# A change to a kernel

A Trainium2 kernel in Tile for eight cores. Each change is traced through the code before it is run; then its result is given, and at the end why.

## The inputs

From the reference program:

~~~python
kernel_name = 'mk_decoder_postln_d1_seqx_r4_b8bfa3'
~~~

The reference program's inputs, by name, type and shape, before any split over the cores:

~~~text
x: bfloat16 [4, 512, 256]
ctx_1024: bfloat16 [4, 512, 256]
L0_attn_w_q: bfloat16 [256, 256]
L0_attn_w_k: bfloat16 [256, 256]
L0_attn_w_v: bfloat16 [256, 256]
L0_attn_w_o: bfloat16 [256, 256]
L0_xattn_w_sim: bfloat16 [768]
L0_xattn_b_sim: bfloat16 [1]
L0_xattn_W_qv: bfloat16 [1024, 256]
L0_xattn_b_qv: bfloat16 [256]
L0_ffn_router_w: bfloat16 [160, 256]
L0_ffn_expert_bias: bfloat16 [160]
L0_ffn_w_gate: bfloat16 [160, 128, 256]
L0_ffn_w_down: bfloat16 [160, 256, 128]
L0_ffn_w_gate_shared: bfloat16 [128, 256]
L0_ffn_w_down_shared: bfloat16 [256, 128]
~~~

## The kernel

This version passes the check below. Lines that stand in the diff are not repeated here, as marked.

~~~python
from concourse import bass, mybir
F32 = mybir.dt.float32
BF = mybir.dt.bfloat16
AF = mybir.ActivationFunctionType
OP = mybir.AluOpType
# ... lines 6 to 11 stand in the diff
        "ctx_1024": (("core_a", "core_b"), None, None),
    }
def kernel(tc, ins, outs):
    nc = tc.nc
    out = outs[0]
    x = ins["x"]
    ctx = ins["ctx_1024"]
    pid = nc.partition_id()
    half = pid % 2
    with (
        tc.tile_pool(name="const", bufs=1) as const,
# ... lines 23 to 29 stand in the diff
    ):
        def big():
# ... lines 32 to 67 stand in the diff
            out=ident[:], in_=ident[:], compare_op=OP.not_equal, fill=1.0,
            base=0, pattern=[[-1, P]], channel_multiplier=1,
# ... lines 70 to 107 stand in the diff
                    nc.tensor.matmul(
                        pk[:, gi * 512:(gi + 1) * 512],
# ... lines 110 to 129 stand in the diff
                nc.tensor.matmul(
                    pv[:, kt * 256:(kt + 1) * 256], lhsT=xT[:, kk, kt * P:(kt + 1) * P],
                    rhs=wvT[:, kk, :], start=(kk == 0), stop=(kk == 1),
                )
# ... lines 134 to 195 stand in the diff
            pov = po[qt][:, 0:272].rearrange("p (h e) -> p h e", e=17)
            nc.vector.reciprocal(rs[:], pov[:, :, 16])
            nc.vector.tensor_tensor(
                out=oc[:, qt, :].rearrange("p (h e) -> p h e", e=16), in0=pov[:, :, 0:16],
# ... lines 200 to 236 stand in the diff
        for kk in range(2):
# ... lines 238 to 263 stand in the diff
        nc.vector.tensor_reduce(
            out=nmr[:], in_=psim[:].rearrange("p (a b) -> p a b", a=2), axis=AX.X, op=OP.max, negate=True,
        )
# ... lines 267 to 272 stand in the diff
            nc.scalar.activation(A[:], psim[:, it * 512:(it + 1) * 512], AF.Exp, bias=nmr[:, it:it + 1], accum_out=rsum[:])
# ... lines 274 to 308 stand in the diff
        nc.vector.tensor_tensor(out=gm[:], in0=pr[:, 0, 257:258], in1=pr[:, 1, 257:258], op=OP.max)
        wgt = work.tile([1, 2], F32, name="wgt")
# ... lines 311 to 400 stand in the diff
        py = [acc() for _ in range(2)]
        def gate(ps_, col, gw, kkw):
            for kk in range(2):
                nc.tensor.matmul(ps_[:, col:col + 256], lhsT=gw(kk), rhs=x2T[:, kk, :], start=(kk == 0), stop=(kk == 1))
        pgs = big()
        gate(pgs, 0, lambda kk: wgsT[:, kk, :], None)
        hs = hp.tile([P, 256], BF, name="hs")
        nc.scalar.activation(hs[:], pgs[:, 0:256], AF.Silu)
# ... lines 409 to 428 stand in the diff
            )
            for q4 in range(2):
                pgt = big()
                for ei in range(4):
                    el = q4 * 4 + ei
                    gate(pgt, ei * 256, lambda kk: gT[:, kk, el * P:(el + 1) * P], None)
                hsil = hp.tile([P, 1024], BF, name="hsil")
                nc.scalar.activation(hsil[:], pgt[:], AF.Silu)
                hw = hp.tile([P, 1024], BF, name="hw")
                nc.vector.tensor_tensor(out=hw[:], in0=hsil[:], in1=cbr[:, q4 * 1024:(q4 + 1) * 1024], op=OP.mult)
                for ei in range(4):
                    el = q4 * 4 + ei
                    last = ch == NCH - 1 and el == 7
                    for it in range(2):
                        nc.tensor.matmul(
                            py[it][:, 0:256], lhsT=hw[:, ei * 256 + it * P:ei * 256 + (it + 1) * P],
# ... lines 445 to 454 stand in the diff
            inc = cc.remote_dma_broadcast_einops(
                yall[:], yb[:].rearrange("p a b -> p (a b)"), remote_sem=recv, repeat="R p f -> S p R f",
            )
            cc.wait_inc(recv, inc, acquire=[yall[:]])
        ov = out.rearrange("b (f t p) d -> p (b f) t d", f=2, p=P)
        for r2 in range(2):
            nc.sync.dma_start(
                out=ov[:, 4 * r2:4 * r2 + 4], in_=yall[:, 4 * r2:4 * r2 + 4, :].rearrange("p r (t d) -> p r t d", t=2),
            )
~~~

## The check

Each version is built for the chip and then run in the instruction-level simulator with its race detector on. The run must end, and the outputs must be finite and agree with the reference within bounds. A version can fail by a data race, a semaphore race, a deadlock, NaN or inf, wrong values, a read of memory that it has not written, or a refusal by the build. The simulator fills memory that was never written with NaN and refuses most reads of bytes that still belong to an earlier tile. Tile gives a tile its slot at its first write; tiles of one tag take their slots in the order in which the code first writes them, while other ready work may be reordered; a deadlock over slots is found when the kernel is built. The race detector takes semaphore waits and drains, with what follows from them, as order. Queue order serves between TensorE's matmuls and transposes, except in the row-tile case below; on another engine it does not order a compute instruction's write after an earlier compute instruction's read, whatever the distance. It also counts as data races, when nothing orders them, two engines on one PSUM bank and 32-partition quadrant, reads included; two matmuls from different row tiles of one tiling mode into one bank and quadrant; and two Pool instructions in which different Q7 cores both read or both write the same 16 partitions, the cores being counted from each operand's start partition. A wait on an engine's compute instruction covers its earlier compute instructions. Most reads of SBUF or PSUM bytes last written under another tensor's name are refused, padding included.

## Change 1, to the kernel above

~~~diff
--- before.py
+++ after.py
@@ -6,6 +6,7 @@
 AX = mybir.AxisListType
 P = 128
 NE = 160
+EARLY = 9
 def input_shard_spec():
     return {
         "x": (("core_a", "core_b"), None, None),
@@ -23,7 +24,7 @@
         tc.tile_pool(name="acts", bufs=1) as acts,
         tc.tile_pool(name="work", bufs=2) as work,
         tc.tile_pool(name="wts", bufs=10) as wts,
-        tc.tile_pool(name="hp", bufs=3) as hp,
+        tc.tile_pool(name="hp", bufs=2) as hp,
         tc.tile_pool(name="dram", bufs=1, space=bass.MemoryType.DRAM) as dram,
         tc.tile_pool(name="psS", bufs=3, space=bass.MemoryType.PSUM) as psS,
         tc.tile_pool(name="psA", bufs=2, space=bass.MemoryType.PSUM) as psA,
@@ -32,36 +33,31 @@
             return psS.tile([P, 1024], F32, name="big")
         def acc():
             return psA.tile([P, 512], F32, name="acc")
-        xT = acts.tile([P, 2, 512], BF, name="xT")
-        nc.sync.dma_start_transpose(out=xT[:], in_=x[0, :, :])
+        x_nat = acts.tile([P, 4, 256], BF, name="x_nat")
+        xr = x[0, :, :].rearrange("(t p) d -> p t d", p=P)
+        nc.sync.dma_start(out=x_nat[:, 0:2], in_=xr[:, 0:2])
+        nc.scalar.dma_start(out=x_nat[:, 2:4], in_=xr[:, 2:4])
+        def load_nat(q, name):
+            t = acts.tile([P, 2, 256], BF, name=name + "n")
+            q.dma_start(out=t[:], in_=ins[name][:, :].rearrange("(t p) d -> p t d", p=P))
+            return t
+        wk_n = load_nat(nc.sync, "L0_attn_w_k")
+        wq_n = load_nat(nc.scalar, "L0_attn_w_q")
+        wv_n = load_nat(nc.sync, "L0_attn_w_v")
         def load_wT(name, rows, kk=2):
             t = const.tile([P, kk, rows], BF, name=name + "T")
             nc.sync.dma_start_transpose(out=t[:], in_=ins[name][:, :])
             return t
-        wkT = load_wT("L0_attn_w_k", 256)
-        wqT = load_wT("L0_attn_w_q", 256)
-        wvT = load_wT("L0_attn_w_v", 256)
         woT = load_wT("L0_attn_w_o", 256)
         cT = const.tile([P, 2, 512], BF, name="cT")
         nc.sync.dma_start_transpose(out=cT[:], in_=ctx[0, :, :])
         rwT = load_wT("L0_ffn_router_w", NE)
         wgsT = load_wT("L0_ffn_w_gate_shared", P)
         wdsT = load_wT("L0_ffn_w_down_shared", 256, 1)
-        x_own = acts.tile([P, 2, 256], BF, name="x_own")
-        nc.scalar.dma_start(
-            out=x_own[:],
-            in_=x[0, bass.ds(half * 256, 256), :].rearrange("(t p) d -> p t d", p=P),
-        )
         c_nat = const.tile([P, 4, 256], BF, name="c_nat")
         nc.scalar.dma_start(out=c_nat[:], in_=ctx[0, :, :].rearrange("(t p) d -> p t d", p=P))
         wqv = const.tile([P, 8, 256], BF, name="wqv")
         nc.scalar.dma_start(out=wqv[:], in_=ins["L0_xattn_W_qv"][:, :].rearrange("(t p) d -> p t d", p=P))
-        wsim_r = const.tile([6, P], BF, name="wsim_r")
-        nc.gpsimd.dma_start(out=wsim_r[:], in_=ins["L0_xattn_w_sim"][:].rearrange("(t p) -> t p", p=P))
-        bqv = const.tile([1, 256], BF, name="bqv")
-        nc.gpsimd.dma_start(out=bqv[:], in_=ins["L0_xattn_b_qv"][:].rearrange("(o d) -> o d", o=1))
-        ebias = const.tile([1, NE], BF, name="ebias")
-        nc.gpsimd.dma_start(out=ebias[:], in_=ins["L0_ffn_expert_bias"][:].rearrange("(o d) -> o d", o=1))
         ident = const.tile([P, P], F32, name="ident")
         nc.gpsimd.memset(ident[:], 0.0)
         nc.gpsimd.affine_select(
@@ -70,38 +66,82 @@
         )
         identb = const.tile([P, P], BF, name="identb")
         nc.vector.tensor_copy(identb[:], ident[:])
+        wkP = const.tile([P, 2, 16, 32], BF, name="wkP")
+        wqP = const.tile([P, 2, 16, 32], BF, name="wqP")
+        nc.vector.memset(wkP[:], 0.0)
+        nc.vector.memset(wqP[:], 0.0)
+        vA = acts.tile([P, 4, 16, 17], BF, name="vA")
+        nc.gpsimd.memset(vA[:], 1.0)
+        mps = [acts.tile([P, 2, 4, 32], BF, name=f"mp{i}") for i in range(2)]
+        for m in mps:
+            nc.gpsimd.memset(m[:], 0.0)
         ones_f = const.tile([1, P], F32, name="ones_f")
-        nc.vector.memset(ones_f[:], 1.0)
+        nc.gpsimd.memset(ones_f[:], 1.0)
         ones_b = const.tile([1, P], BF, name="ones_b")
-        nc.vector.memset(ones_b[:], 1.0)
-        epsc = const.tile([P, 1], F32, name="epsc")
-        nc.vector.memset(epsc[:], 1e-5)
+        nc.gpsimd.memset(ones_b[:], 1.0)
+        nhalf = const.tile([P, 4], F32, name="nhalf")
+        nc.gpsimd.memset(nhalf[:, 0:2], -0.5)
+        nc.gpsimd.memset(nhalf[:, 2:4], -1.0)
+        x1b = acts.tile([P, 2, 257], BF, name="x1b")
+        nc.gpsimd.memset(x1b[:], 1.0)
         row16 = const.tile([P, 1], F32, name="row16")
         nc.vector.tensor_reduce(
             out=row16[:], in_=ident[:].rearrange("p (j c) -> p j c", c=32)[:, :, 16:17],
             axis=AX.XY, op=OP.add,
         )
-        rwT_f = const.tile([P, 2, NE], F32, name="rwT_f")
-        nc.gpsimd.tensor_copy(rwT_f[:], rwT[:])
-        wsim = const.tile([P, 6], F32, name="wsim")
-        ps = acc()
-        psb = ps[:].bitcast(BF)
-        nc.tensor.transpose(psb[:, 0:6], wsim_r[:], identb[0:6, 0:6])
-        nc.vector.tensor_copy(wsim[:], psb[:, 0:6])
-        wkP = const.tile([P, 2, 16, 32], BF, name="wkP")
-        wqP = const.tile([P, 2, 16, 32], BF, name="wqP")
-        nc.gpsimd.memset(wkP[:], 0.0)
-        nc.gpsimd.memset(wqP[:], 0.0)
-        nc.vector.tensor_copy(wkP[:, :, :, 0:16], wkT[:].rearrange("p k (h e) -> p k h e", e=16))
+        wsim_r = const.tile([6, P], BF, name="wsim_r")
+        nc.gpsimd.dma_start(out=wsim_r[:], in_=ins["L0_xattn_w_sim"][:].rearrange("(t p) -> t p", p=P))
+        bqv = const.tile([1, 2, 256], BF, name="bqv")
+        for r in range(2):
+            nc.gpsimd.dma_start(out=bqv[:, r, :], in_=ins["L0_xattn_b_qv"][:].rearrange("(o d) -> o d", o=1))
+        ebias = const.tile([1, NE], BF, name="ebias")
+        nc.gpsimd.dma_start(out=ebias[:], in_=ins["L0_ffn_expert_bias"][:].rearrange("(o d) -> o d", o=1))
+        bsim = const.tile([P, 1], BF, name="bsim")
+        nc.gpsimd.dma_start(out=bsim[:], in_=ins["L0_xattn_b_sim"][:].rearrange("(o d) -> o d", o=1).to_broadcast([P, 1]))
+        wg_all, wd_all = ins["L0_ffn_w_gate"], ins["L0_ffn_w_down"]
+        chunks = {}
+        def load_chunk(ch):
+            e0 = ch * 8
+            gT = wts.tile([P, 2, 1024], BF, name="gT")
+            dT = wts.tile([P, 1, 2048], BF, name="dT")
+            t1 = nc.sync.dma_start_transpose(out=gT[:], in_=wg_all[e0:e0 + 8, :, :].rearrange("e i h -> (e i) h"))
+            t2 = nc.sync.dma_start_transpose(out=dT[:], in_=wd_all[e0:e0 + 8, :, :].rearrange("e h i -> (e h) i"))
+            chunks[ch] = (gT, dT)
+            return t1, t2
+        for ch in range(EARLY):
+            load_chunk(ch)
+        xT = acts.tile([P, 2, 512], BF, name="xT")
+        def tr_bank(srcs):
+            pt = acc()
+            ptb = pt[:].bitcast(BF)
+            for i, b in enumerate(srcs):
+                nc.tensor.transpose(ptb[:, i * P:(i + 1) * P], b, identb[:])
+            return ptb
+        for hx in range(2):
+            ptb = tr_bank([x_nat[:, 2 * hx + t, kk * P:(kk + 1) * P] for kk in range(2) for t in range(2)])
+            nc.vector.tensor_copy(
+                xT[:, :, hx * 256:(hx + 1) * 256], ptb[:, 0:512].rearrange("p (k c) -> p k c", k=2),
+            )
+        ptb = tr_bank([wk_n[:, t, kk * P:(kk + 1) * P] for kk in range(2) for t in range(2)])
+        nc.scalar.copy(
+            wkP[:, :, :, 0:16], ptb[:, 0:512].rearrange("p (k h e) -> p k h e", k=2, e=16),
+        )
+        ptb = tr_bank([wq_n[:, t, kk * P:(kk + 1) * P] for kk in range(2) for t in range(2)])
         nc.vector.tensor_scalar(
-            wqP[:, :, :, 0:16], wqT[:].rearrange("p k (h e) -> p k h e", e=16), 0.25, None, op0=OP.mult,
+            wqP[:, :, :, 0:16], ptb[:, 0:512].rearrange("p (k h e) -> p k h e", k=2, e=16), 0.25, None, op0=OP.mult,
         )
         xTo = acts.tile([P, 2, 256], BF, name="xTo")
         nc.vector.tensor_copy(xTo[:], xT[:, :, bass.ds(half * 256, 256)])
+        wvT = acts.tile([P, 2, 256], BF, name="wvT")
+        ptb = tr_bank([wv_n[:, t, kk * P:(kk + 1) * P] for kk in range(2) for t in range(2)])
+        nc.scalar.copy(wvT[:].rearrange("p a b -> p (a b)"), ptb[:, 0:512])
         kT = acts.tile([P, 4, 512], BF, name="kT")
         qT = acts.tile([P, 4, 256], BF, name="qT")
+        pq = big()
+        pks = []
         for g2 in range(2):
             pk = big()
+            pks.append(pk)
             for gi in range(2):
                 g = g2 * 2 + gi
                 for kk in range(2):
@@ -110,20 +150,81 @@
                         lhsT=wkP[:, kk, 4 * g:4 * g + 4, :].rearrange("p h e -> p (h e)"),
                         rhs=xT[:, kk, :], start=(kk == 0), stop=(kk == 1),
                     )
-            nc.scalar.activation(
-                kT[:, 2 * g2:2 * g2 + 2, :].rearrange("p a b -> p (a b)"), pk[:], AF.Identity, bias=row16[:],
-            )
-        pq = big()
-        for g in range(4):
-            for kk in range(2):
-                nc.tensor.matmul(
-                    pq[:, g * 256:(g + 1) * 256],
-                    lhsT=wqP[:, kk, 4 * g:4 * g + 4, :].rearrange("p h e -> p (h e)"),
-                    rhs=xTo[:, kk, :], start=(kk == 0), stop=(kk == 1),
-                )
-        nc.vector.tensor_copy(qT[:].rearrange("p a b -> p (a b)"), pq[:])
-        vA = acts.tile([P, 4, 16, 17], BF, name="vA")
-        nc.gpsimd.memset(vA[:], 1.0)
+                nc.scalar.activation(
+                    kT[:, g, :], pk[:, gi * 512:(gi + 1) * 512], AF.Identity, bias=row16[:],
+                )
+            for gi in range(2):
+                g = g2 * 2 + gi
+                for kk in range(2):
+                    nc.tensor.matmul(
+                        pq[:, g * 256:(g + 1) * 256],
+                        lhsT=wqP[:, kk, 4 * g:4 * g + 4, :].rearrange("p h e -> p (h e)"),
+                        rhs=xTo[:, kk, :], start=(kk == 0), stop=(kk == 1),
+                    )
+            nc.vector.tensor_copy(qT[:, 2 * g2:2 * g2 + 2, :].rearrange("p a b -> p (a b)"), pq[:, g2 * 512:(g2 + 1) * 512])
+        x_own = acts.tile([P, 2, 256], BF, name="x_own")
+        nc.gpsimd.tensor_copy(x_own[:], x_nat[:, bass.ds(half * 2, 2), :])
+        qTm = acts.tile([P, 4, 256], BF, name="qTm")
+        po = [acc() for _ in range(2)]
+        mxs = {}
+        def max_step(g, qt, hp2):
+            if g not in mxs:
+                mxs[g] = work.tile([P, 2, 4], F32, name="mx")
+            s = big()
+            for hh in range(2):
+                j = 2 * hp2 + hh
+                nc.tensor.matmul(
+                    s[:, hh * 512:(hh + 1) * 512],
+                    lhsT=qT[32 * j:32 * j + 32, g, qt * P:(qt + 1) * P],
+                    rhs=kT[32 * j:32 * j + 32, g, :], start=True, stop=True,
+                    tile_position=(32 * j, 0),
+                )
+            nc.vector.tensor_reduce(
+                out=mxs[g][:, qt, 2 * hp2:2 * hp2 + 2], in_=s[:].rearrange("p (a b) -> p a b", a=2),
+                axis=AX.X, op=OP.max, negate=True,
+            )
+        def max_done(g):
+            mp = mps[g % 2]
+            nc.vector.tensor_copy(mp[:, :, :, 16], mxs[g][:])
+            for qt in range(2):
+                nc.tensor.matmul(
+                    po[qt][:, 272:400], lhsT=mp[:, qt, :, :].rearrange("p a b -> p (a b)"),
+                    rhs=identb[:], start=True, stop=True,
+                )
+                nc.vector.tensor_tensor(
+                    out=qTm[:, g, qt * P:(qt + 1) * P], in0=po[qt][:, 272:400], in1=qT[:, g, qt * P:(qt + 1) * P], op=OP.add,
+                )
+        pTs = {}
+        def soft_scores(g, hp2, kp):
+            if kp == 0:
+                pTs[g, hp2] = work.tile([P, 2, 2, 2, 256], BF, name="pT", bufs=3)
+            pT = pTs[g, hp2]
+            s = big()
+            for ki in range(2):
+                for hh in range(2):
+                    j = 2 * hp2 + hh
+                    kt = 2 * kp + ki
+                    nc.tensor.matmul(
+                        s[:, hh * 512 + ki * 256:hh * 512 + (ki + 1) * 256],
+                        lhsT=kT[32 * j:32 * j + 32, g, kt * P:(kt + 1) * P],
+                        rhs=qTm[32 * j:32 * j + 32, g, :], start=True, stop=True,
+                        tile_position=(32 * j, 0),
+                    )
+            nc.scalar.activation(pT[:, kp].rearrange("p a b c -> p (a b c)"), s[:], AF.Exp)
+        def soft_av(g, hp2):
+            pT = pTs[g, hp2]
+            for hh in range(2):
+                h = 4 * g + 2 * hp2 + hh
+                for qt in range(2):
+                    for kt in range(4):
+                        nc.tensor.matmul(
+                            po[qt][:, h * 17:(h + 1) * 17],
+                            lhsT=pT[:, kt // 2, hh, kt % 2, qt * P:(qt + 1) * P],
+                            rhs=vA[:, kt, h, :], start=(kt == 0), stop=(kt == 3),
+                        )
+        for st in range(4):
+            max_step(0, st // 2, st % 2)
+        max_done(0)
         pv = big()
         for kt in range(4):
             for kk in range(2):
@@ -134,62 +235,20 @@
         nc.scalar.copy(
             vA[:, :, :, 0:16], pv[:].rearrange("p (t h e) -> p t h e", t=4, e=16),
         )
-        qTm = acts.tile([P, 4, 256], BF, name="qTm")
+        pend = None
         for g in range(4):
-            mx = work.tile([P, 2, 4], F32, name="mx")
-            for qt in range(2):
-                for hp2 in range(2):
-                    s = big()
-                    for hh in range(2):
-                        j = 2 * hp2 + hh
-                        nc.tensor.matmul(
-                            s[:, hh * 512:(hh + 1) * 512],
-                            lhsT=qT[32 * j:32 * j + 32, g, qt * P:(qt + 1) * P],
-                            rhs=kT[32 * j:32 * j + 32, g, :], start=True, stop=True,
-                            tile_position=(32 * j, 0),
-                        )
-                    nc.vector.tensor_reduce(
-                        out=mx[:, qt, 2 * hp2:2 * hp2 + 2], in_=s[:].rearrange("p (a b) -> p a b", a=2),
-                        axis=AX.X, op=OP.max, negate=True,
-                    )
-            mp = work.tile([P, 2, 4, 32], BF, name="mp")
-            nc.gpsimd.memset(mp[:], 0.0)
-            nc.gpsimd.tensor_copy(mp[:, :, :, 16], mx[:])
-            pm = acc()
-            for qt in range(2):
-                nc.tensor.matmul(
-                    pm[:, qt * P:(qt + 1) * P], lhsT=mp[:, qt, :, :].rearrange("p a b -> p (a b)"),
-                    rhs=identb[:], start=True, stop=True,
-                )
-            nc.vector.tensor_tensor(out=qTm[:, g, :], in0=pm[:, 0:256], in1=qT[:, g, :], op=OP.add)
-        po = [acc() for _ in range(2)]
-        for g in range(4):
-            for hp2 in range(2):
-                pT = work.tile([P, 2, 2, 2, 256], BF, name="pT")
-                for kp in range(2):
-                    s = big()
-                    for ki in range(2):
-                        for hh in range(2):
-                            j = 2 * hp2 + hh
-                            kt = 2 * kp + ki
-                            nc.tensor.matmul(
-                                s[:, hh * 512 + ki * 256:hh * 512 + (ki + 1) * 256],
-                                lhsT=kT[32 * j:32 * j + 32, g, kt * P:(kt + 1) * P],
-                                rhs=qTm[32 * j:32 * j + 32, g, :], start=True, stop=True,
-                                tile_position=(32 * j, 0),
-                            )
-                    nc.scalar.activation(
-                        pT[:, kp].rearrange("p a b c -> p (a b c)"), s[:], AF.Exp,
-                    )
-                for hh in range(2):
-                    h = 4 * g + 2 * hp2 + hh
-                    for qt in range(2):
-                        for kt in range(4):
-                            nc.tensor.matmul(
-                                po[qt][:, h * 17:(h + 1) * 17],
-                                lhsT=pT[:, kt // 2, hh, kt % 2, qt * P:(qt + 1) * P],
-                                rhs=vA[:, kt, h, :], start=(kt == 0), stop=(kt == 3),
-                            )
+            for st in range(4):
+                if g < 3:
+                    max_step(g + 1, st // 2, st % 2)
+                soft_scores(g, st // 2, st % 2)
+                if pend is not None and st % 2 == 1:
+                    soft_av(*pend)
+                    pend = None
+                if st % 2 == 1:
+                    pend = (g, st // 2)
+            if g < 3:
+                max_done(g + 1)
+        soft_av(*pend)
         oc = acts.tile([P, 2, 256], BF, name="oc")
         for qt in range(2):
             rs = work.tile([P, 16], F32, name="rs")
@@ -200,37 +259,46 @@
                 in1=rs[:].unsqueeze(2).to_broadcast([P, 16, 16]), op=OP.mult,
             )
         def transpose_rows(src, dst):
-            for kk in range(2):
-                pt = acc()
-                ptb = pt[:].bitcast(BF)
-                for qt in range(2):
-                    nc.tensor.transpose(ptb[:, qt * P:(qt + 1) * P], src[:, qt, kk * P:(kk + 1) * P], identb[:])
-                nc.vector.tensor_copy(dst[:, kk, :], ptb[:, 0:256])
-        def layernorm(h, outs_):
-            st = work.tile([P, 6], F32, name="st")
-            mv = work.tile([P, 2], F32, name="mv")
-            rstd = work.tile([P, 1], F32, name="rstd")
-            nc.vector.bn_stats(out=st[:], in_=h)
-            nc.vector.bn_aggr(out=mv[:], in_=st[:])
-            nc.scalar.activation(rstd[:], mv[:, 1:2], AF.Ln, bias=epsc[:])
-            nc.scalar.activation(rstd[:], rstd[:], AF.Exp, scale=-0.5)
-            for o in outs_:
-                nc.vector.tensor_scalar(o, h, mv[:, 0:1], rstd[:], op0=OP.subtract, op1=OP.mult)
+            ptb = tr_bank([src[:, qt, kk * P:(kk + 1) * P] for kk in range(2) for qt in range(2)])
+            nc.vector.tensor_copy(dst[:].rearrange("p a b -> p (a b)"), ptb[:, 0:512])
+        def ln_stats(h):
+            mv = work.tile([P, 2, 2], F32, name="mv")
+            rstd = work.tile([P, 2], F32, name="rstd")
+            for it in range(2):
+                st = work.tile([P, 6], F32, name="st")
+                nc.vector.bn_stats(out=st[:], in_=h[it])
+                nc.vector.bn_aggr(out=mv[:, it, :], in_=st[:])
+            nc.gpsimd.tensor_scalar(rstd[:], mv[:, :, 1], 1e-5, None, op0=OP.add)
+            nc.gpsimd.tensor_tensor(out=rstd[:], in0=rstd[:], in1=nhalf[:, 0:2], op=OP.pow)
+            return mv, rstd
+        def ln_out(eng, o, h, mv, rstd, it):
+            eng.tensor_scalar(o, h, mv[:, it, 0:1], rstd[:, it:it + 1], op0=OP.subtract, op1=OP.mult)
         ocT = acts.tile([P, 2, 256], BF, name="ocT")
         transpose_rows(oc, ocT)
         x1 = acts.tile([P, 2, 256], F32, name="x1")
-        x1b = acts.tile([P, 2, 257], BF, name="x1b")
-        nc.vector.memset(x1b[:], 1.0)
+        pw = acc()
+        h1 = work.tile([P, 2, 256], F32, name="hh", bufs=1)
         for qt in range(2):
-            pw = acc()
-            for kk in range(2):
-                nc.tensor.matmul(
-                    pw[:, 0:256], lhsT=ocT[:, kk, qt * P:(qt + 1) * P], rhs=woT[:, kk, :],
+            for kk in range(2):
+                nc.tensor.matmul(
+                    pw[:, qt * 256:(qt + 1) * 256], lhsT=ocT[:, kk, qt * P:(qt + 1) * P], rhs=woT[:, kk, :],
                     start=(kk == 0), stop=(kk == 1),
                 )
-            h = work.tile([P, 256], F32, name="h")
-            nc.vector.tensor_tensor(out=h[:], in0=pw[:, 0:256], in1=x_own[:, qt, :], op=OP.add)
-            layernorm(h[:], [x1[:, qt, :], x1b[:, qt, 0:256]])
+            nc.vector.tensor_tensor(out=h1[:, qt, :], in0=pw[:, qt * 256:(qt + 1) * 256], in1=x_own[:, qt, :], op=OP.add)
+        mv, rstd = ln_stats([h1[:, 0, :], h1[:, 1, :]])
+        for qt in range(2):
+            ln_out(nc.vector, x1b[:, qt, 0:256], h1[:, qt, :], mv, rstd, qt)
+        for qt in range(2):
+            ln_out(nc.gpsimd, x1[:, qt, :], h1[:, qt, :], mv, rstd, qt)
+        wsim = const.tile([P, 6], F32, name="wsim")
+        ps = acc()
+        psb = ps[:].bitcast(BF)
+        nc.tensor.transpose(psb[:, 0:6], wsim_r[:], identb[0:6, 0:6])
+        nc.vector.tensor_copy(wsim[:], psb[:, 0:6])
+        wsimb = const.tile([P, 6], BF, name="wsimb")
+        nc.vector.tensor_copy(wsimb[:], wsim[:])
+        bsimf = const.tile([P, 1], F32, name="bsimf")
+        nc.vector.tensor_copy(bsimf[:], bsim[:])
         x1T = acts.tile([P, 2, 256], BF, name="x1T")
         transpose_rows(x1b, x1T)
         z = acts.tile([P, 2, 256], BF, name="z")
@@ -238,26 +306,20 @@
             nc.vector.tensor_scalar(
                 z[:, kk, :], x1T[:, kk, :], wsim[:, 4 + kk:5 + kk], wsim[:, 2 + kk:3 + kk], op0=OP.mult, op1=OP.add,
             )
-        wsimb = const.tile([P, 6], BF, name="wsimb")
-        nc.vector.tensor_copy(wsimb[:], wsim[:])
-        bsim = const.tile([P, 1], BF, name="bsim")
-        nc.gpsimd.dma_start(out=bsim[:], in_=ins["L0_xattn_b_sim"][:].rearrange("(o d) -> o d", o=1).to_broadcast([P, 1]))
-        bsimf = const.tile([P, 1], F32, name="bsimf")
-        nc.vector.tensor_copy(bsimf[:], bsim[:])
         pa = acc()
         AT = acts.tile([P, 4, 256], BF, name="AT")
         mrow = acts.tile([P, 2], F32, name="mrow")
+        psim = big()
+        for it in range(2):
+            for kk in range(2):
+                nc.tensor.matmul(
+                    psim[:, it * 512:(it + 1) * 512], lhsT=z[:, kk, it * P:(it + 1) * P], rhs=cT[:, kk, :],
+                    start=(kk == 0), stop=(kk == 1),
+                )
         for it in range(2):
             for kk in range(2):
                 nc.tensor.matmul(
                     pa[:, it:it + 1], lhsT=x1T[:, kk, it * P:(it + 1) * P], rhs=wsimb[:, kk:kk + 1],
-                    start=(kk == 0), stop=(kk == 1),
-                )
-        psim = big()
-        for it in range(2):
-            for kk in range(2):
-                nc.tensor.matmul(
-                    psim[:, it * 512:(it + 1) * 512], lhsT=z[:, kk, it * P:(it + 1) * P], rhs=cT[:, kk, :],
                     start=(kk == 0), stop=(kk == 1),
                 )
         nmr = work.tile([P, 2], F32, name="nmr")
@@ -267,6 +329,29 @@
         nc.vector.scalar_tensor_tensor(
             out=mrow[:], in0=pa[:, 0:2], scalar=bsimf[:], in1=nmr[:], op0=OP.add, op1=OP.subtract,
         )
+        mm = work.tile([P, 1], F32, name="mm")
+        nc.vector.tensor_tensor(out=mm[:], in0=mrow[:, 0:1], in1=mrow[:, 1:2], op=OP.max)
+        pt = acc()
+        nc.tensor.transpose(pt[0:1, 0:P], mm[:], ident[:])
+        mine = acts.tile([1, 264], F32, name="mine")
+        nc.gpsimd.memset(mine[:], 0.0)
+        nc.vector.tensor_reduce(out=mine[:, 257:258], in_=pt[0:1, 0:P], axis=AX.X, op=OP.max)
+        nc.tensor.matmul(pt[:, 256:257], lhsT=ones_f[:], rhs=mine[:, 257:258], start=True, stop=True)
+        nloc = work.tile([P, 1], F32, name="nloc")
+        nc.vector.tensor_scalar(nloc[:], pt[:, 256:257], -1.0, None, op0=OP.mult)
+        u = work.tile([P, 2], BF, name="u")
+        nc.scalar.activation(u[:], mrow[:], AF.Exp, bias=nloc[:])
+        pv2 = acc()
+        for it in range(2):
+            nc.tensor.matmul(
+                pv2[0:1, 0:257], lhsT=u[:, it:it + 1], rhs=x1b[:, it, :], start=(it == 0), stop=(it == 1),
+            )
+        nc.vector.tensor_copy(mine[:, 0:257], pv2[0:1, 0:257])
+        every = acts.tile([1, 8, 264], F32, name="every")
+        with tc.collective(replica_groups=[list(range(8))], shared_outs=[every[:]], sems=1) as cc:
+            (recv,) = cc.sems
+            inc = cc.remote_dma_broadcast_einops(every[:], mine[:], remote_sem=recv, repeat="R p f -> S p R f")
+            xw = cc.wait_inc(recv, inc, acquire=[every[:]])
         for it in range(2):
             A = work.tile([P, 512], BF, name="A")
             rsum = work.tile([P, 1], F32, name="rsum")
@@ -274,35 +359,33 @@
             rinv = work.tile([P, 1], F32, name="rinv")
             nc.vector.reciprocal(rinv[:], rsum[:])
             nc.vector.tensor_scalar(A[:], A[:], rinv[:], None, op0=OP.mult)
-            pt = acc()
-            ptb = pt[:].bitcast(BF)
+            ptb = tr_bank([A[:, jt * P:(jt + 1) * P] for jt in range(4)])
+            nc.vector.tensor_copy(AT[:, :, it * P:(it + 1) * P], ptb[:, 0:512].rearrange("p (j c) -> p j c", j=4))
+        hqT = acts.tile([P, 2, 256], BF, name="hqT")
+        xhT = acts.tile([P, 2, 256], BF, name="xhT")
+        xcT = acts.tile([P, 2, 256], BF, name="xcT")
+        for dh in range(2):
+            pg = acc()
             for jt in range(4):
-                nc.tensor.transpose(ptb[:, jt * P:(jt + 1) * P], A[:, jt * P:(jt + 1) * P], identb[:])
-            nc.vector.tensor_copy(AT[:, :, it * P:(it + 1) * P], ptb[:, 0:512].rearrange("p (j c) -> p j c", j=4))
-        mm = work.tile([P, 1], F32, name="mm")
-        nc.vector.tensor_tensor(out=mm[:], in0=mrow[:, 0:1], in1=mrow[:, 1:2], op=OP.max)
-        pt = acc()
-        nc.tensor.transpose(pt[0:1, 0:P], mm[:], ident[:])
-        mine = acts.tile([1, 264], F32, name="mine")
-        nc.vector.memset(mine[:], 0.0)
-        nc.vector.tensor_reduce(out=mine[:, 257:258], in_=pt[0:1, 0:P], axis=AX.X, op=OP.max)
-        pt2 = acc()
-        nc.tensor.matmul(pt2[:, 0:1], lhsT=ones_f[:], rhs=mine[:, 257:258], start=True, stop=True)
-        nloc = work.tile([P, 1], F32, name="nloc")
-        nc.vector.tensor_scalar(nloc[:], pt2[:, 0:1], -1.0, None, op0=OP.mult)
-        u = work.tile([P, 2], BF, name="u")
-        nc.scalar.activation(u[:], mrow[:], AF.Exp, bias=nloc[:])
-        pv2 = acc()
-        for it in range(2):
-            nc.tensor.matmul(
-                pv2[0:1, 0:257], lhsT=u[:, it:it + 1], rhs=x1b[:, it, :], start=(it == 0), stop=(it == 1),
-            )
-        nc.vector.tensor_copy(mine[:, 0:257], pv2[0:1, 0:257])
-        every = acts.tile([1, 8, 264], F32, name="every")
-        with tc.collective(replica_groups=[list(range(8))], shared_outs=[every[:]], sems=1) as cc:
-            (recv,) = cc.sems
-            inc = cc.remote_dma_broadcast_einops(every[:], mine[:], remote_sem=recv, repeat="R p f -> S p R f")
-            xw = cc.wait_inc(recv, inc, acquire=[every[:]])
+                nc.tensor.matmul(
+                    pg[:, 0:256], lhsT=c_nat[:, jt, dh * P:(dh + 1) * P], rhs=AT[:, jt, :],
+                    start=(jt == 0), stop=(jt == 3),
+                )
+            nc.scalar.copy(hqT[:, dh, :], pg[:, 0:256])
+            nc.vector.tensor_tensor(out=xhT[:, dh, :], in0=pg[:, 0:256], in1=x1T[:, dh, :], op=OP.mult)
+        x2 = acts.tile([P, 2, 256], F32, name="x2")
+        feats = [x1T, hqT, xhT, xcT]
+        pf = acc()
+        def feat(it, f):
+            for kk in range(2):
+                nc.tensor.matmul(
+                    pf[:, it * 256:(it + 1) * 256], lhsT=feats[f][:, kk, it * P:(it + 1) * P], rhs=wqv[:, 2 * f + kk, :],
+                    start=False, stop=(f == 3 and kk == 1 and it == 1),
+                )
+        nc.tensor.matmul(pf[:], lhsT=ones_b[:], rhs=bqv[:].rearrange("o r d -> o (r d)"), start=True, stop=False)
+        for it in range(2):
+            for f in range(3):
+                feat(it, f)
         pr = work.tile([1, 2, 264], F32, name="pr")
         nc.vector.tensor_copy(pr[:], every[:, bass.ds((pid // 2) * 2, 2), :])
         gm = work.tile([1, 1], F32, name="gm")
@@ -311,90 +394,84 @@
         nc.vector.tensor_scalar(wgt[:], pr[:, :, 257], gm[:], None, op0=OP.subtract)
         nc.scalar.activation(wgt[:], wgt[:], AF.Exp)
         sw = work.tile([1, 2], F32, name="sw")
+        tot = work.tile([1, 1], F32, name="tot")
         nc.vector.tensor_tensor(out=sw[:], in0=pr[:, :, 256], in1=wgt[:], op=OP.mult)
-        tot = work.tile([1, 1], F32, name="tot")
         nc.vector.tensor_reduce(out=tot[:], in_=sw[:], axis=AX.X, op=OP.add)
         nc.vector.reciprocal(tot[:], tot[:])
         nc.vector.tensor_scalar(wgt[:], wgt[:], tot[:], None, op0=OP.mult)
-        hcb = work.tile([1, 256], F32, name="hcb")
-        nc.vector.tensor_scalar(hcb[:], pr[:, 0, 0:256], wgt[:, 0:1], None, op0=OP.mult)
-        nc.vector.scalar_tensor_tensor(
-            out=hcb[:], in0=pr[:, 1, 0:256], scalar=wgt[:, 1:2], in1=hcb[:], op0=OP.mult, op1=OP.add,
-        )
         ph = acc()
         for kk in range(2):
-            nc.tensor.matmul(ph[:, kk:kk + 1], lhsT=hcb[:, kk * P:(kk + 1) * P], rhs=ones_f[:, 0:1], start=True, stop=True)
+            for r in range(2):
+                nc.tensor.matmul(
+                    ph[:, kk:kk + 1], lhsT=pr[:, r, kk * P:(kk + 1) * P], rhs=wgt[:, r:r + 1],
+                    start=(r == 0), stop=(r == 1),
+                )
         hc = work.tile([P, 2], F32, name="hc")
         nc.vector.tensor_copy(hc[:], ph[:, 0:2])
-        hqT = acts.tile([P, 2, 256], BF, name="hqT")
-        xhT = acts.tile([P, 2, 256], BF, name="xhT")
-        xcT = acts.tile([P, 2, 256], BF, name="xcT")
         for dh in range(2):
-            pg = acc()
-            for jt in range(4):
-                nc.tensor.matmul(
-                    pg[:, 0:256], lhsT=c_nat[:, jt, dh * P:(dh + 1) * P], rhs=AT[:, jt, :],
-                    start=(jt == 0), stop=(jt == 3),
-                )
-            nc.scalar.copy(hqT[:, dh, :], pg[:, 0:256])
-            nc.vector.tensor_tensor(out=xhT[:, dh, :], in0=pg[:, 0:256], in1=x1T[:, dh, :], op=OP.mult)
             nc.vector.tensor_scalar(xcT[:, dh, :], x1T[:, dh, :], hc[:, dh:dh + 1], None, op0=OP.mult)
-        x2 = acts.tile([P, 2, 256], F32, name="x2")
-        feats = [x1T, hqT, xhT, xcT]
-        for it in range(2):
-            pf = acc()
-            nc.tensor.matmul(pf[:, 0:256], lhsT=ones_b[:], rhs=bqv[:], start=True, stop=False)
-            for f in range(4):
-                for kk in range(2):
-                    nc.tensor.matmul(
-                        pf[:, 0:256], lhsT=feats[f][:, kk, it * P:(it + 1) * P], rhs=wqv[:, 2 * f + kk, :],
-                        start=False, stop=(f == 3 and kk == 1),
-                    )
-            h = work.tile([P, 256], F32, name="h")
-            nc.vector.tensor_tensor(out=h[:], in0=pf[:, 0:256], in1=x1[:, it, :], op=OP.add)
-            layernorm(h[:], [x2[:, it, :]])
+        h2 = work.tile([P, 2, 256], F32, name="hh", bufs=1)
+        for it in range(2):
+            feat(it, 3)
+        nc.vector.tensor_tensor(
+            out=h2[:].rearrange("p a b -> p (a b)"), in0=pf[:], in1=x1[:].rearrange("p a b -> p (a b)"), op=OP.add,
+        )
+        mv, rstd = ln_stats([h2[:, 0, :], h2[:, 1, :]])
+        for it in range(2):
+            ln_out(nc.vector, x2[:, it, :], h2[:, it, :], mv, rstd, it)
+        rwT_f = const.tile([P, 2, NE], F32, name="rwT_f")
+        nc.gpsimd.tensor_copy(rwT_f[:], rwT[:])
+        ebf = const.tile([1, NE], F32, name="ebf")
+        nc.gpsimd.tensor_copy(ebf[:], ebias[:])
         x2Tf = acts.tile([P, 2, 256], F32, name="x2Tf")
         x2T = acts.tile([P, 2, 256], BF, name="x2T")
-        for kk in range(2):
-            pt = acc()
-            for it in range(2):
-                nc.tensor.transpose(pt[:, it * P:(it + 1) * P], x2[:, it, kk * P:(kk + 1) * P], ident[:])
-            nc.vector.tensor_copy(x2T[:, kk, :], pt[:, 0:256])
-            nc.vector.tensor_copy(x2Tf[:, kk, :], pt[:, 0:256])
-        ebf = const.tile([1, NE], F32, name="ebf")
-        nc.gpsimd.tensor_copy(ebf[:], ebias[:])
+        pt = acc()
+        for it in range(2):
+            for kk in range(2):
+                nc.tensor.transpose(pt[:, it * 256 + kk * P:it * 256 + (kk + 1) * P], x2[:, it, kk * P:(kk + 1) * P], ident[:])
+        ptv = pt[:].rearrange("p (t k c) -> p t k c", t=2, k=2)
+        for it in range(2):
+            nc.vector.tensor_copy(x2Tf[:, :, it * P:(it + 1) * P], ptv[:, it])
+        for it in range(2):
+            nc.scalar.copy(x2T[:, :, it * P:(it + 1) * P], ptv[:, it])
         cw0 = acts.tile([P, 256], BF, name="cw0")
         cw1 = acts.tile([32, 256], BF, name="cw1")
-        for it in range(2):
-            pl = acc()
-            nc.tensor.matmul(pl[:, 0:NE], lhsT=ones_f[:], rhs=ebf[:], start=True, stop=False)
-            for kk in range(2):
-                nc.tensor.matmul(
-                    pl[:, 0:NE], lhsT=x2Tf[:, kk, it * P:(it + 1) * P], rhs=rwT_f[:, kk, :],
+        pl = acc()
+        lg = acts.tile([P, 2, NE], F32, name="lg")
+        for it in range(2):
+            nc.tensor.matmul(pl[:, it * NE:(it + 1) * NE], lhsT=ones_f[:], rhs=ebf[:], start=True, stop=False)
+            for kk in range(2):
+                nc.tensor.matmul(
+                    pl[:, it * NE:(it + 1) * NE], lhsT=x2Tf[:, kk, it * P:(it + 1) * P], rhs=rwT_f[:, kk, :],
                     start=False, stop=(kk == 1),
                 )
-            lg = work.tile([P, NE], F32, name="lg")
-            nc.scalar.copy(lg[:], pl[:, 0:NE])
-            sg = work.tile([P, NE], F32, name="sg")
-            nc.scalar.activation(sg[:], pl[:, 0:NE], AF.Sigmoid)
+            nc.vector.tensor_copy(lg[:, it, :], pl[:, it * NE:(it + 1) * NE])
+        eneg = acts.tile([P, 2, NE], F32, name="eneg")
+        nc.scalar.activation(eneg[:].rearrange("p a b -> p (a b)"), pl[:, 0:2 * NE], AF.Exp, scale=-1.0)
+        nc.gpsimd.tensor_scalar(eneg[:], eneg[:], 1.0, None, op0=OP.add)
+        nc.gpsimd.tensor_tensor(out=eneg[:], in0=eneg[:], in1=nhalf[:, 2:3].unsqueeze(2).to_broadcast([P, 2, NE]), op=OP.pow)
+        rep = acts.tile([P, 2, NE], F32, name="rep")
+        for it in range(2):
             t8 = work.tile([P, 8], F32, name="t8")
-            nc.vector.max(out=t8[:], in_=lg[:])
-            rep = work.tile([P, NE], F32, name="rep")
-            nc.vector.match_replace(out=rep[:], in_to_replace=t8[:], in_values=lg[:], imm_value=-3.0e38)
-            nc.vector.tensor_tensor(out=rep[:], in0=rep[:], in1=lg[:], op=OP.not_equal)
-            nc.vector.tensor_tensor(out=sg[:], in0=sg[:], in1=rep[:], op=OP.mult)
-            ssum = work.tile([P, 1], F32, name="ssum")
-            nc.vector.tensor_reduce(out=ssum[:], in_=sg[:], axis=AX.X, op=OP.add)
-            nc.vector.tensor_scalar(ssum[:], ssum[:], 1e-9, None, op0=OP.add)
-            nc.vector.reciprocal(ssum[:], ssum[:])
-            cb = work.tile([P, NE], BF, name="cb")
-            nc.vector.tensor_scalar(cb[:], sg[:], ssum[:], 2.5, op0=OP.mult, op1=OP.mult)
-            pt = acc()
-            ptb = pt[:].bitcast(BF)
-            nc.tensor.transpose(ptb[:, 0:P], cb[:, 0:P], identb[:])
-            nc.tensor.transpose(ptb[0:32, P:2 * P], cb[:, P:NE], identb[:])
-            nc.vector.tensor_copy(cw0[:, it * P:(it + 1) * P], ptb[:, 0:P])
-            nc.vector.tensor_copy(cw1[:, it * P:(it + 1) * P], ptb[0:32, P:2 * P])
+            nc.vector.max(out=t8[:], in_=lg[:, it, :])
+            nc.vector.match_replace(out=rep[:, it, :], in_to_replace=t8[:], in_values=lg[:, it, :], imm_value=-3.0e38)
+        nc.vector.tensor_tensor(out=rep[:], in0=rep[:], in1=lg[:], op=OP.not_equal)
+        sg = acts.tile([P, 2, NE], F32, name="sg")
+        nc.vector.tensor_tensor(out=sg[:], in0=rep[:], in1=eneg[:], op=OP.mult)
+        ssum = work.tile([P, 2], F32, name="ssum")
+        nc.vector.tensor_reduce(out=ssum[:], in_=sg[:], axis=AX.X, op=OP.add)
+        nc.vector.tensor_scalar(ssum[:], ssum[:], 1e-9, None, op0=OP.add)
+        nc.vector.reciprocal(ssum[:], ssum[:])
+        cb = acts.tile([P, 2, NE], BF, name="cb")
+        for it in range(2):
+            nc.vector.tensor_scalar(cb[:, it, :], sg[:, it, :], ssum[:, it:it + 1], 2.5, op0=OP.mult, op1=OP.mult)
+        pt = acc()
+        ptb = pt[:].bitcast(BF)
+        for it in range(2):
+            nc.tensor.transpose(ptb[:, it * P:(it + 1) * P], cb[:, it, 0:P], identb[:])
+            nc.tensor.transpose(ptb[0:32, (2 + it) * P:(3 + it) * P], cb[:, it, P:NE], identb[:])
+        nc.vector.tensor_copy(cw0[:], ptb[:, 0:256])
+        nc.vector.tensor_copy(cw1[:], ptb[0:32, 256:512])
         cd = dram.tile([NE, 256], BF, name="cd")
         nc.scalar.dma_start(out=cd[0:P, :], in_=cw0[:])
         nc.scalar.dma_start(out=cd[P:NE, :], in_=cw1[:])
@@ -409,20 +486,16 @@
         for it in range(2):
             nc.tensor.matmul(py[it][:, 0:256], lhsT=hs[:, it * P:(it + 1) * P], rhs=wdsT[:, 0, :], start=True, stop=False)
         NCH = 20
-        wg_all, wd_all = ins["L0_ffn_w_gate"], ins["L0_ffn_w_down"]
         for ch in range(NCH):
             e0 = ch * 8
-            gT = wts.tile([P, 2, 1024], BF, name="gT")
-            dT = wts.tile([P, 1, 2048], BF, name="dT")
-            t1 = nc.sync.dma_start_transpose(out=gT[:], in_=wg_all[e0:e0 + 8, :, :].rearrange("e i h -> (e i) h"))
-            t2 = nc.sync.dma_start_transpose(out=dT[:], in_=wd_all[e0:e0 + 8, :, :].rearrange("e h i -> (e h) i"))
-            if ch >= 6:
-                for t in (t1, t2):
+            if ch not in chunks:
+                for t in load_chunk(ch):
                     tc.add_manual_dep(
                         t.ins, xw.ins.name,
                         mybir.DependencyInfo(mybir.DependencyClass.Sync, mybir.DependencyReason.DATA),
                         reason="after the exchange",
                     )
+            gT, dT = chunks[ch]
             cbr = hp.tile([P, 2048], BF, name="cbr")
             nc.scalar.dma_start(
                 out=cbr[:], in_=cd[e0:e0 + 8, :].rearrange("e t -> (e t)").rearrange("(o n) -> o n", o=1).to_broadcast([P, 2048]),
@@ -445,10 +518,12 @@
                             rhs=dT[:, 0, el * 256:(el + 1) * 256], start=False, stop=last,
                         )
         yb = acts.tile([P, 2, 256], BF, name="yb")
-        for it in range(2):
-            h = work.tile([P, 256], F32, name="h")
-            nc.vector.tensor_tensor(out=h[:], in0=py[it][:, 0:256], in1=x2[:, it, :], op=OP.add)
-            layernorm(h[:], [yb[:, it, :]])
+        h3 = work.tile([P, 2, 256], F32, name="hh", bufs=1)
+        for it in range(2):
+            nc.vector.tensor_tensor(out=h3[:, it, :], in0=py[it][:, 0:256], in1=x2[:, it, :], op=OP.add)
+        mv, rstd = ln_stats([h3[:, 0, :], h3[:, 1, :]])
+        for it in range(2):
+            ln_out(nc.vector, yb[:, it, :], h3[:, it, :], mv, rstd, it)
         yall = acts.tile([P, 8, 512], BF, name="yall")
         with tc.collective(replica_groups=[list(range(8))], shared_outs=[yall[:]], sems=1) as cc:
             (recv,) = cc.sems
~~~

### Trace

1. Hunks in order.
 - `EARLY = 9`; `hp` goes from 3 slots to 2.
 - Loads: x, w_k, w_q, w_v arrive in natural layout (`x_nat`, `load_nat`); the small Pool DMAs of `wsim_r`, `bqv` and `ebias` move down; `bqv` becomes [1,2,256].
 - Constants: `mps`, `nhalf`, `x1b` and `vA` are preset early; `epsc` goes. `load_chunk` runs for chunks 0 to 8.
 - `tr_bank` puts four bf16 transposes into one `acc` bank; kT/qT are evacuated by piece.
 - Attention is pipelined, with pm moved into `po[qt][:, 272:400]`; pT gets 3 slots.
 - LayerNorm uses Pool `pow`. The exchange moves ahead of the A softmax. `pf` becomes one 512-column group; `ph` takes two-term sums; router and final norm are batched.

2. Layout of `tr_bank`. Sources run kk outer, t inner, so column (kk*2+t)*128+c is row t*128+c of w, with w's column kk*128+i on partition i. For w_k, "p (k h e)" with k=2, e=16 gives h=16, matching `wkP[:, :, :, 0:16]`. For x, trip hx=1 uses tiles 2 and 3 and writes xT columns 256:512. The four transposes fill 1 KiB of a 2 KiB bank in even, unit-step runs, the form in which the Trainium skill's PSUM page puts each element at its own address. The zeros at e=16..31 come from the Vector memset of the same tile, so Tile orders the ScalarE copy after it.

3. `x_own` is copied by Pool from `x_nat[:, bass.ds(half * 2, 2), :]`. For half=1 that is tiles 2,3 = rows 256..511, the same rows as the removed DMA's half*256. Both operands are in SBUF, and both DMA halves are under x_nat's name. Right bytes.

4. Are there enough PSUM slots around pq? psS has 3 slots of two banks, psA 2 of one: 16 KiB, full. First writes are pk0, pq, pk1: three slots. pk0's bank gi is read by ScalarE while PE writes the other; pq's columns 0:512 are one bank, read after g=0,1 finish. The first s takes pk0's slot once its two activations end, and these need nothing later. No cycle.

5. psA during attention. The last `tr_bank` before po is wvT; then both po tiles hold both slots until oc. pm no longer asks for an acc, pv and s are big, so nobody waits on psA. Afterwards oc's transpose, pw, ps, x1b's transpose, pa, pt, pv2, two A banks, two pg, pf: at most two alive at once. With pf open, ph takes the other slot and frees after `hc`; feat 3 needs xcT, which needs hc, already computed. Then pt, pl, pt, and py twice. No cycle there either.

6. `max_done` in the po bank: could `start=True` on columns 272:400 break a softmax sum? That flag clears bits over the whole bank. An av group is kt=0..3 consecutively for one h and qt, stop at kt=3. max_done(g+1) is written after soft_av(g,0) and before soft_av(g,1), so between closed groups. But kt=0,1 and kt=2,3 depend on different exp instructions, so could the scheduler slip something between? All these matmuls are in one tensor's bank, where two TensorE instructions keep queue order, and kt=2's exp was emitted before soft_av. Cleared bits do not erase data; finished heads stay. Columns end at 400, heads at 272. VectorE's read of the bank is serialized against PE writes by the same per-bank tracking. Intact.

7. Pipeline by hand. g=0: st0 scores(0,0,0); st1 scores(0,0,1), pend=(0,0); st3 flushes (0,0), pend=(0,1); max_done(1). g=1: st1 flushes (0,1), pend=(1,0); st3 flushes (1,0). g=3 ends with pend=(3,1), flushed after the loop. Eight av calls. At most two pT tiles are alive, of three. max_step's st//2, st%2 are qt, hp2, four per group, filling all of mx before max_done. mp0 is reused at g=2 under the same name, so Vector's write waits for g=0's matmuls; its other columns stay zero from the Pool memset.

8. Row tiles: in both score functions j picks bank hh, and ki repeats the same j in it. So no two row tiles meet in one bank within a tile, and a reused slot comes after its reader, which waited for the matmuls. This closes on `hh * 512`.

9. Norm. mv is [P,2,2]; bn_aggr fills `mv[:, it, :]`, `mv[:, :, 1]` is the variances. Pool adds 1e-5, then raises to nhalf = -0.5: 1/sqrt. All operands are fp32 in SBUF at partition 0, so each Q7 core keeps its own partitions. The Trainium skill does not say whether Pool's elementwise add has a `pow` op; a refusal there is the main unknown. x1b's column 256 stays 1.0 from the early memset. "hh" with one slot: h1's last reader is Pool's x1 write, which precedes h2, since h2 reads x1; h2's last reader precedes h3.

10. Exchange: mine is zeroed by Pool, columns 257 and 0:257 are written by Vector, then sent; 258..263 are zeros. pt holds the transpose, and the matmul at column 256 reads mine, so it follows the reduction. The A work after it shares nothing with every. Could the transposes meet the remote writes? Chunks 9+ depend on xw, and Tile serializes transposes against remote sends. Nine early chunks fit 10 slots; chunk 10 waits for chunk 0's matmuls, which depend on no later sync DMA.

11. pf: one bias matmul, K=1, 512 columns, starts the whole bank; feats add with start=False in both halves; the stop falls on the last it=1 matmul. The it=0 half gets no stop of its own, but both halves are one 512-column group, which that stop ends; on hardware, the page says, last_mm has no effect. ph: kk=0 closes before kk=1 starts, and pr·wgt over r equals the former hcb. wgt is normalized before use.

12. Router. pl has 320 fp32 columns in one bank; it=0 closes before it=1's start, which clears bits only. exp(-x)+1 to power -1 is the sigmoid; `nhalf[:, 2:3]` broadcasts to [P,2,160], value -1. x2's transposes use it*256+kk*128, matching "p (t k c)". cb: columns (2+it)*128 on 32 partitions go to cw1 from 256:512. Vector and ScalarE readers of one tile's bank are serialized by Tile.

13. Space per partition: wts 81920, hp 2*8704 = 17408, pT 12288, the other work tiles near 10 KiB, acts about 56 KiB, const about 20 KiB: below 200 KiB against some 208, partly estimated, with a margin over 5 KiB. No leftover name: epsc, wkT, wqT and layernorm have no remaining user in the printed code.

14. Weighing. No fault was followed to a failure. The riskiest new access is pm in the po bank, closed by stop at kt=3 and same-bank queue order. The remaining doubt is `pow` on Pool and the dynamic Pool copy. The forecast is a pass.

Verdict before the run: it passes the check (chance of passing: 79 in 100).

### Result

The version passed the check.

## Why change 1 passed

A near version was refused by the build:

~~~text
ValueError: Not enough space for pool "hp" with 25.5 kb per partition, max_allocated=0 in MemoryType.SB. There was 20.1875 kb per partition left
Pool allocated at kernel.py:33
~~~

From that version to this one (the hunks that bear on the fault; 4 others are left out):

~~~diff
--- before.py
+++ after.py
@@ -25,5 +25,5 @@
         tc.tile_pool(name="work", bufs=2) as work,
         tc.tile_pool(name="wts", bufs=10) as wts,
-        tc.tile_pool(name="hp", bufs=3) as hp,
+        tc.tile_pool(name="hp", bufs=2) as hp,
         tc.tile_pool(name="dram", bufs=1, space=bass.MemoryType.DRAM) as dram,
         tc.tile_pool(name="psS", bufs=3, space=bass.MemoryType.PSUM) as psS,
@@ -91,6 +92,7 @@
         wsim_r = const.tile([6, P], BF, name="wsim_r")
         nc.gpsimd.dma_start(out=wsim_r[:], in_=ins["L0_xattn_w_sim"][:].rearrange("(t p) -> t p", p=P))
-        bqv = const.tile([1, 256], BF, name="bqv")
-        nc.gpsimd.dma_start(out=bqv[:], in_=ins["L0_xattn_b_qv"][:].rearrange("(o d) -> o d", o=1))
+        bqv = const.tile([1, 2, 256], BF, name="bqv")
+        for r in range(2):
+            nc.gpsimd.dma_start(out=bqv[:, r, :], in_=ins["L0_xattn_b_qv"][:].rearrange("(o d) -> o d", o=1))
         ebias = const.tile([1, NE], BF, name="ebias")
         nc.gpsimd.dma_start(out=ebias[:], in_=ins["L0_ffn_expert_bias"][:].rearrange("(o d) -> o d", o=1))
@@ -276,5 +278,5 @@
         x1 = acts.tile([P, 2, 256], F32, name="x1")
         pw = acc()
-        h1 = acts.tile([P, 2, 256], F32, name="h1")
+        h1 = work.tile([P, 2, 256], F32, name="hh", bufs=1)
         for qt in range(2):
             for kk in range(2):
@@ -379,8 +381,8 @@
                 nc.tensor.matmul(
                     pf[:, it * 256:(it + 1) * 256], lhsT=feats[f][:, kk, it * P:(it + 1) * P], rhs=wqv[:, 2 * f + kk, :],
-                    start=False, stop=(f == 3 and kk == 1),
-                )
-        for it in range(2):
-            nc.tensor.matmul(pf[:, it * 256:(it + 1) * 256], lhsT=ones_b[:], rhs=bqv[:], start=True, stop=False)
+                    start=False, stop=(f == 3 and kk == 1 and it == 1),
+                )
+        nc.tensor.matmul(pf[:], lhsT=ones_b[:], rhs=bqv[:].rearrange("o r d -> o (r d)"), start=True, stop=False)
+        for it in range(2):
             for f in range(3):
                 feat(it, f)
@@ -409,8 +411,10 @@
         for dh in range(2):
             nc.vector.tensor_scalar(xcT[:, dh, :], x1T[:, dh, :], hc[:, dh:dh + 1], None, op0=OP.mult)
-        h2 = acts.tile([P, 2, 256], F32, name="h2")
+        h2 = work.tile([P, 2, 256], F32, name="hh", bufs=1)
         for it in range(2):
             feat(it, 3)
-            nc.vector.tensor_tensor(out=h2[:, it, :], in0=pf[:, it * 256:(it + 1) * 256], in1=x1[:, it, :], op=OP.add)
+        nc.vector.tensor_tensor(
+            out=h2[:].rearrange("p a b -> p (a b)"), in0=pf[:], in1=x1[:].rearrange("p a b -> p (a b)"), op=OP.add,
+        )
         mv, rstd = ln_stats([h2[:, 0, :], h2[:, 1, :]])
         for it in range(2):
@@ -514,5 +519,5 @@
                         )
         yb = acts.tile([P, 2, 256], BF, name="yb")
-        h3 = acts.tile([P, 2, 256], F32, name="h3")
+        h3 = work.tile([P, 2, 256], F32, name="hh", bufs=1)
         for it in range(2):
             nc.vector.tensor_tensor(out=h3[:, it, :], in0=py[it][:, 0:256], in1=x2[:, it, :], op=OP.add)
~~~

The tightest place is SBUF space. One `hp` slot set holds `hs` 512 B, `cbr` 4096 B, `hsil` 2048 B and `hw` 2048 B: 8704 B. Three sets are 26112 B, the message's 25.5 KiB, against 20.1875 KiB left. `bufs=2` asks for 17 KiB, which fits even what the near version had left.

The `h1`, `h2`, `h3` and `bqv` lines move the remainder. `h1`, `h2` and `h3` took 2 KiB each in `acts`; sharing `name="hh", bufs=1` returns 4 KiB, and the wider `bqv` takes 0.5 KiB. That leaves about 23.69 KiB for `hp`: 17 KiB fits with about 6.69 KiB over, while three sets would still miss by about 1.81 KiB. So `bufs=2` decides. The rule is the message's.

The sharing is safe: `h2` is computed from `x1`, the last thing made from `h1`, and `h3` from `x2`, made from `h2`.

The near version also opened a second `start=True` group in `pf`'s bank while the `it=0` group still awaited `feat(0, 3)`. By the PSUM page this clears that group's bits, and `feat(0, 3)` then overwrites its sum. This was not run, since the build stopped first. The single 512-column bias matmul into `pf[:]` removes it.

The trace in hindsight. The forecast was right; step 13 carried the deciding sum and step 11 the `pf` order. Step 13 is false in "acts about 56 KiB": the `acts` tiles sum to 64608 B, 63.1 KiB. It is false in "below 200 KiB": const 20224, acts 64608, work 21824, wts 81920 and hp 17408 make 205984 B, 201.2 KiB. Its margin over 5 KiB holds, at about 6.69 KiB, but rested on estimates. Step 14 ranked the `po` bank as riskiest and left space out. The pass settles the doubts about `pow` on Pool and the dynamic Pool copy, for build and simulator; a chip was not run.

To carry over. When a change moves per-iteration tiles into a single-buffered pool and widens prefetch, add every pool up in bytes, each tag times its `bufs`; and when two sums share a PSUM bank, check that no `start=True` falls while the other still awaits a term.
